# A change to a kernel

A Trainium2 kernel in raw Bass. Each change is traced through the code before it is run; then its result is given, and at the end why.

## The inputs

The reference program's inputs, by name, type and shape:

~~~text
x: float32 [4, 1024, 256]
ctx_1024: float32 [4, 77, 256]
fside_BxS_0: float32 [4, 1024]
mask_BxS2_bk0: bool [4, 77]
L0_xattn_ln_gamma: float32 [256]
L0_xattn_null_kv: float32 [2, 64]
L0_xattn_Wq: float32 [256, 512]
L0_xattn_Wkv: float32 [256, 1024]
L0_xattn_Wo: float32 [512, 256]
L0_xattn_out_gamma: float32 [256]
L0_xattn_w_gate: float32 [256, 8]
L0_xattn_w1: float32 [8, 256, 1024]
L0_xattn_w2: float32 [8, 1024, 256]
L0_ffn_gate_w: float32 [8, 256]
L0_ffn_W1: float32 [8, 256, 1024]
L0_ffn_b1: float32 [8, 1024]
L0_ffn_W2: float32 [8, 1024, 256]
L0_ffn_b2: float32 [8, 256]
L0_ffn_sW1: float32 [256, 1024]
L0_ffn_sb1: float32 [1024]
L0_ffn_sW2: float32 [1024, 256]
L0_ffn_sb2: float32 [256]
~~~

## The kernel

This version passes the check below. Parts that the changes do not touch are left out, as marked.

~~~python
from contextlib import ExitStack
import concourse.bass as bass
from concourse import mybir
F32 = mybir.dt.float32
F32R = mybir.dt.float32r
I32 = mybir.dt.int32
U8 = mybir.dt.uint8
ALU = mybir.AluOpType
ACT = mybir.ActivationFunctionType
AX = mybir.AxisListType
ds = bass.ds
P = 128
B, N, D = 4, 1024, 256
KC = D // P
# ... lines 15 to 21 left out
E = 8
F = 1024
FC = F // P
CAP = 2 * N // E
THRESH = 0.2
T = B * N
# ... lines 28 to 39 stand in the diff
SPARE = 2 * P
S1ROWS = S1 + 2 * T
EPS = 1e-5
FMAX = 3.4028234663852886e38
RSQRT_SEED = 1597463007.0
def build(nc, io):
    with ExitStack() as ctx:
        def sb(name, shape, dt=F32):
            return ctx.enter_context(nc.sbuf_tensor(name, shape, dt))
        def sem(name):
            return ctx.enter_context(nc.semaphore(name))
        bank = [ctx.enter_context(nc.psum_tensor(f"bank{i}", [P, 512], F32)) for i in range(8)]
        xs1 = nc.dram_tensor("xs1", [S1ROWS, RW], F32).ap()
        xs2 = nc.dram_tensor("xs2", [S2, RW], F32).ap()
        xn2 = nc.dram_tensor("xn2", [T, D], F32).ap()
        x2b = nc.dram_tensor("x2b", [T, D], F32).ap()
        acc1 = nc.dram_tensor("acc1", [T + SPARE, D], F32).ap()
        out = io["out"]
        AR = sb("AR", [P, NT, RW])
        ident = sb("ident", [P, P])
# ... lines 60 to 65 left out
        sb2 = sb("sb2", [P, D])
        sb1 = sb("sb1", [P, FC])
        wg2 = sb("wg2", [P, KC, E])
# ... lines 69 to 73 left out
        xn = text + y
# ... lines 75 to 77 left out
        ln = sb("ln", [P, 7, NT])
        LG = sb("LG", [P, NT, E])
        RA = sb("RA", [P, NT, E])
        RB = sb("RB", [P, NT, E])
        rows6 = RB[:, :, 0:6]
# ... lines 83 to 90 left out
        cmp = TO[:].rearrange("p k e j -> p (k e j)")[:, 0:E * NT // 2].rearrange("p (e n) -> p e n", e=E)
        e8 = sb("e8", [P, 5, E])
        OHT = sb("OHT", [P, G2, E])
        oht2 = SCN[:].rearrange("p k e j -> p (k e j)")[:, 0:G2 * E].rearrange("p (t e) -> p t e", e=E)
# ... lines 95 to 100 stand in the diff
            X = sa("X", [P, NT, D])
            area = sa("area", [P, 12288])
            KB = area[:, 0:2496].rearrange("p (b q c) -> p b q c", b=B, q=NQ)
            VB = area[:, 2496:6592].rearrange("p (b q c) -> p b q c", b=B, q=NQ)
            MQ = area[:, 6592:11584].rearrange("p (b k c) -> p b k c", b=B, k=KC)
            VW = sa("VW", [P, B, PC, D])
            area3 = sa("area3", [P, 4712])
            wkv = area3[:, 0:2048].rearrange("p (k n) -> p k n", k=KC)
            wqT = area3[:, 2048:3072].rearrange("p (q n) -> p q n", q=NQ)
            wo = area3[:, 3072:4096].rearrange("p (q n) -> p q n", q=NQ)
            ctxT = area3[:, 4096:4712].rearrange("p (k n) -> p k n", k=KC)
# ... lines 112 to 115 left out
            tT = sa("tT", [P, 2, KC, P])
            aT = sa("aT", [P, 2, KC, P])
# ... lines 118 to 127 left out
            seg1 = sa("seg1", [P, 2 * E * HT])
# ... lines 129 to 131 left out
            gcol = sa("gcol", [P, KC])
# ... lines 133 to 136 left out
            wg1 = sa("wg1", [P, KC, E])
# ... lines 138 to 142 left out
        x_h = [sb(f"x_h{i}", [P, KC, R], F32R) for i in range(2)]
        x_l = [sb(f"x_l{i}", [P, KC, R], F32R) for i in range(2)]
        gel = sb("gel", [P, FC // 2, 2 * R])
        x2 = [raw[:, 2 * i:2 * i + 2, :].rearrange("p q f -> p (q f)").rearrange("p (t d) -> p t d", t=TPB)
# ... lines 147 to 152 stand in the diff
            "kv_ps", "k_ev", "v_ev", "m_ps", "m_ev", "vw_ps", "vw_ev", "maskb_ready"))
        (text_ready, textT_ps, textT_ready, att_ps, z_ready, rstd_ready, tanh_ready, a_ready,
         aT_ps, aT_ready, gate_ps, gate_ready) = (sem(n) for n in (
             "text_ready", "textT_ps", "textT_ready", "att_ps", "z_ready", "rstd_ready", "tanh_ready", "a_ready",
             "aT_ps", "aT_ready", "gate_ps", "gate_ready"))
        text_kept = [sem(f"text_kept{i}") for i in range(2)]
        a_kept = [sem(f"a_kept{i}") for i in range(2)]
        (score_ps, score_ready, max_ready, sub_ready, exp_ready, rec_ready, prob_ready, probT_ps,
         probT_ready) = (sem(n) for n in (
             "score_ps", "score_ready", "max_ready", "sub_ready", "exp_ready", "rec_ready", "prob_ready",
             "probT_ps", "probT_ready"))
        dve_self = sem("dve_self")
        rt_sub, rt_exp, rt_hot, rt_pos, rt_taken, rt_done = (sem(n) for n in (
            "rt_sub", "rt_exp", "rt_hot", "rt_pos", "rt_taken", "rt_done"))
        rows_out, rows_out2 = [sem(f"rows_out{i}") for i in range(2)], sem("rows_out2")
        x_rows = [sem(f"x_rows{i}") for i in range(2)]
        meta_in = [sem(f"meta_in{i}") for i in range(2)]
        b1_in = [sem(f"b1_in{i}") for i in range(2)]
        b2_in = [sem(f"b2_in{i}") for i in range(2)]
        w1_in, w2_in, x_low, h_low, gelu_done = (sem(n) for n in ("w1_in", "w2_in", "x_low", "h_low", "gelu_done"))
        w_high = [sem(f"w{m}_high") for m in (1, 2)]
        w_low = [sem(f"w{m}_low") for m in (1, 2)]
# ... lines 175 to 180 stand in the diff
        y_in = [sem(f"y_in{i}") for i in range(2)]
        xn_out = [sem(f"xn_out{i}") for i in range(4)]
        c_tanh, c_norm, c_bias, cT_ps, cT_ready, cg_ps, cg_ready = (sem(n) for n in (
# ... lines 184 to 189 stand in the diff
        block = ctx.enter_context(nc.Block())
        def rows(dram, g, width=D):
            return dram[ds(g * R, R), 0:width].rearrange("(h p) d -> p h d", p=P)
        def run_steps(eng, step, lo, first, last, hi, chain=None, per=0):
            for s in range(lo, first):
                step(s, s % 2)
            if last > first:
                with eng.Fori(first // 2, last // 2) as i:
                    if chain:
                        chain.enter((i - first // 2) * per)
                    step(2 * i, 0)
                    step(2 * i + 1, 1)
                    if chain:
                        chain.leave((last - first) // 2, per)
            for s in range(last, hi):
                step(s, s % 2)
        def wait_apart(eng, cell, own, n):
            eng.wait_ge(own, n)
            eng.tensor_tensor(cell[:, 1:2], cell[:, 0:1], cell[:, 0:1], ALU.add)
        class Chain:
            def __init__(self, eng, own):
                self.eng, self.own, self.n, self.base = eng, own, 0, 0
            def link(self, ins, scratch=None):
                ins.then_inc(self.own, 1)
                self.n += 1
                if scratch:
                    wait_apart(self.eng, scratch, self.own, self.base + self.n)
                else:
                    self.eng.wait_ge(self.own, self.base + self.n)
            def enter(self, base):
                self.base, self.at = base, self.n
            def leave(self, turns, per):
                assert self.n - self.at == per, (self.n - self.at, per)
                self.n, self.base = self.at + turns * per, 0
        def slots_of(g, par, half):
            return 2 * g - par - (G1 - 2) * half
        def known(s, least):
            return not isinstance(s, int) or s >= least
# ... lines 228 to 230 left out
        def _(sp):
# ... lines 232 to 247 left out
            for b in range(B):
                sp.dma_start(X[:, b * TPB:(b + 1) * TPB, :],
                             io["x"][b * N:(b + 1) * N, :].rearrange("(t p) d -> p t d", p=P)).then_inc(x_in, 16)
            def copy_step(s, par):
                if below(s, NP_):
                    sp.wait_ge(text_ready, s + 1)
                    sp.dma_start(AR[:, ds(2 * s, 2), 0:D], text[par][:]).then_inc(text_kept[par], 16)
                if known(s, 3):
                    sp.wait_ge(a_ready, s - 2)
                    sp.dma_start(AR[:, ds(2 * s - 6, 2), 0:D], act_a[1 - par][:]).then_inc(a_kept[1 - par], 16)
                    sp.dma_start(rows(acc1, s - 3), act_a[1 - par][:]).then_inc(a_kept[1 - par], 16)
            run_steps(sp, copy_step, 0, 4, NP_, NP_ + 3)
            def w1_load(n, e, name):
                if known(n, 1):
                    sp.wait_ge(w_low[0], 2 * n)
                sp.dma_start(raw[:, 0:2, :], io[name][ds(e, 1), :, :].rearrange("o p (k f) -> p (o k) f", k=KC)).then_inc(w1_in, 16)
            def w2_load(n, e, name):
                if known(n, 1):
                    sp.wait_ge(w_low[1], 2 * n)
                sp.dma_start(raw[:, 2:4, :], io[name][ds(e, 1), :, :].rearrange("o p (h f) -> p (o h) f", h=2)).then_inc(w2_in, 16)
            sp.wait_ge(att_ps, NP_)
            w1_load(0, 0, "W1a")
            w2_load(0, 0, "W2a")
            sp.wait_ge(rows_out[0], 16 * 2 * HT)
# ... lines 272 to 275 left out
            def moe1_loads(n, half, following, names):
                for k in range(2):
                    x_load(2 * n + k, k, rows(xs1, slots_of(2 * n + k, k, half)))
                    (w1_load, w2_load)[k](n + 1, following, names[k])
            moe1_loads(0, 0, 1, ("W1a", "W2a"))
            with sp.Fori(1, E - 1) as n:
# ... lines 282 to 306 stand in the diff
                sp.dma_start(y[t][:], rows(x2b, t)).then_inc(y_in[t], 16)
            def shared_store(t, par):
                sp.wait_ge(y_ready, G1 + t + 1)
                sp.dma_start(rows(out, t), y[par][:]).then_inc(shared_out[par], 16)
            x_load(G1 + 2, 0, rows(xn2, 2))
            def shared_step(t, par):
                if below(t, GS - 3):
                    x_load(G1 + t + 3, 1 - par, rows(xn2, t + 3))
                shared_store(t, par)
                sp.wait_ge(shared_out[par], 16 * (t // 2 + 1))
                sp.dma_start(y[par][:], rows(x2b, t + 2)).then_inc(y_in[par], 16)
            run_steps(sp, shared_step, 0, 0, GS - 4, GS - 4)
            sp.wait_ge(rt_done, 3)
            def expert_of(t):
                return sp.value_load(eid[0:1, ds(t, 1)], min_val=0, max_val=E - 1)
            def routed_w1(t, par):
# ... lines 323 to 325 left out
                sp.dma_start(b1b[par][:], io["b1"][ds(e, 1), :, :].rearrange("o p c -> p (o c)")).then_inc(b1_in[par], 16)
                w1_load(SHARED + 1 + t, e, "W1b")
            def routed_w2(t, par):
# ... lines 329 to 332 left out
                sp.dma_start(b2b[par][:], io["b2"][ds(e, 1), :].broadcast_to([P, D])).then_inc(b2_in[par], 16)
# ... lines 334 to 350 left out
            sp.wait_ge(added2, 32 * G2)
# ... lines 352 to 354 left out
        def _(pe):
            mm = nc.tensor.matmul
# ... lines 357 to 386 left out
            pe.wait_ge(m_ev, B * KC)
            pe.wait_ge(vw_ev, B * 3)
            pe.wait_ge(consts, NCONST)
            def count_slots(n, hot, banks):
                pe.wait_ge(rt_hot, n)
                mm(banks[0], upper[:], hot, start=True, stop=True)
                mm(banks[1], ones[:], hot, start=True, stop=True).then_inc(rt_pos, 1)
            def choices(half):
                return OH1[:, half].rearrange("p k j e -> p (k j e)")
            def transposes(dst, src, done):
                for u in range(2):
                    for k in range(KC):
                        last = nc.tensor.transpose(dst[:, (u * KC + k) * P:(u * KC + k + 1) * P],
                                                   src[:, u, k * P:(k + 1) * P], ident[:])
                last.then_inc(done, 1)
# ... lines 402 to 463 left out
            pe.wait_ge(gate_ready, NP_)
# ... lines 465 to 479 left out
            def first_product(g, par, n, wb):
# ... lines 481 to 483 left out
                for j in range(FC // 2):
                    if known(g, 1):
                        pe.wait_ge(h_low, 4 * (g - 1) + j + 1)
                    for c in (2 * j, 2 * j + 1):
                        last = product(bank[1 + j][:, (c % 2) * R:(c % 2 + 1) * R],
                                       lambda k, part: (w_h, w_l)[part][wb][:, k, c * P:(c + 1) * P],
                                       lambda k, part: (x_h, x_l)[part][par][:, k, :], KC)
                    last.then_inc(h_ps, 1)
            def second_product(g, par, n, wb):
# ... lines 493 to 497 left out
                for u in range(2):
                    last = product(bank[5 + par][:, u * D:(u + 1) * D],
                                   lambda c, part: (h_h, h_l)[part][par][:, c, u * P:(u + 1) * P],
# ... lines 501 to 541 stand in the diff
                first_product(g, par, None if known(t, 1) else SHARED, 0)
                if known(t, 1):
                    second_product(g - 1, 1 - par, SHARED if isinstance(t, int) and t == 1 else None, 0)
            x_turn(G1, 0)
# ... lines 546 to 548 left out
            run_steps(pe, shared_step, 2, 2, GS, GS)
            def routed_step(t, par):
                g, n = M2 + t, SHARED + 1 + t
                if below(t, G2 - 1):
# ... lines 553 to 555 left out
            run_steps(pe, routed_step, 0, 2, G2 - 1 - (G2 - 1) % 2, G2)
            second_product(M2 + G2 - 1, (G2 - 1) % 2, SHARED + G2, G2 % 2)
        @block.scalar
        def _(act):
            A_ = nc.scalar.activation
# ... lines 561 to 570 left out
            for n in range(B * 3):
# ... lines 572 to 574 left out
                A_(VW[:, b, c:c + w, :].rearrange("p c d -> p (c d)"), bank[4 + n % 4][:, 0:w * D], ACT.Copy).then_inc(vw_ev, 1)
            act.wait_ge(consts, NCONST)
            act.dma_start(acc1[T:T + SPARE, :].rearrange("(h p) d -> p h d", p=P), fill[:, :, 0:D]).then_inc(filled[0], 16)
            act.dma_start(out[T:T + SPARE, :].rearrange("(h p) d -> p h d", p=P), fill[:, :, 0:D]).then_inc(filled[0], 16)
            def empty_slots(m, dram, tiles, c):
                n = min(FILL, tiles - c * FILL)
                for h in range(2 if n > 0 else 0):
                    act.dma_start(dram[c * FILL * R:(c * FILL + n) * R, :].rearrange("(n h p) c -> h p n c", h=2, p=P)[h],
                                  fill[:, h, :].unsqueeze(1).broadcast_to([P, n, RW])).then_inc(filled[m], 16)
            def att_step(s, par):
# ... lines 585 to 590 left out
                def prob_t(u):
                    act.wait_ge(probT_ps, 2 * (s - 2) + u + 1)
                    A_(pT[u][:, 0:4, :].rearrange("p c n -> p (c n)"), bank[3][:], ACT.Copy)
                    A_(pT[u][:, 4, :], bank[4][:, 0:P], ACT.Copy).then_inc(probT_ready, 1)
                def exps(u):
                    act.wait_ge(sub_ready, 2 * s + u + 1)
                    A_(score[par][u][:, 0:SK], score[par][u][:, 0:SK], ACT.Exp).then_inc(exp_ready, 1)
                if Bs:
                    prob_t(0)
                if G:
# ... lines 601 to 603 left out
                    A_(aT[:].rearrange("p u k n -> p (u k n)"), bank[6][:], ACT.Copy).then_inc(aT_ready, 1)
# ... lines 605 to 613 left out
                if below(s, NP_ - 1):
                    act.wait_ge(textT_ps, s + 2)
                    A_(tT[:].rearrange("p u k n -> p (u k n)"), bank[0][:], ACT.Copy).then_inc(textT_ready, 1)
                if A:
                    exps(1)
            def route_exp(n, logits):
                act.wait_ge(rt_sub, n)
                A_(logits, logits, ACT.Exp).then_inc(rt_exp, 1)
            run_steps(act, att_step, -1, 6, 12, 12)
            route_exp(1, RA[:, 0:HT, :])
            run_steps(act, att_step, 12, 12, 14, NP_ + 4)
            route_exp(2, RA[:, HT:NT, :])
            def x_high(g, par):
# ... lines 627 to 629 left out
                A_(x_h[par][:].rearrange("p k r -> p (k r)"), bank[0][:], ACT.Copy).then_inc(xT_ready, 1)
            def w_part(n, q, wb):
                act.wait_ge((w1_in, w2_in)[q // 2], 16 * (n + 1))
                A_(w_h[wb][:, q, :], raw[:, q, :], ACT.Copy).then_inc(w_high[q // 2], 1)
            def pair_of(buf, par, j):
                return buf[par][:, 2 * j:2 * j + 2, :].rearrange("p c r -> p (c r)")
            for i in range(2):
                act.wait_ge(a_kept[i], 32 * NP_ // 2)
# ... lines 638 to 646 stand in the diff
                        act.wait_ge(y_ps, g - 1)
# ... lines 648 to 677 stand in the diff
                for j in range(FC // 2 + 1):
                    if j < FC // 2:
                        act.wait_ge(h_ps, 4 * g + j + 1)
                        act.wait_ge(h_low, 4 * g - 3 + j)
                        for c in (2 * j, 2 * j + 1):
                            last = A_(gel[:, j, (c % 2) * R:(c % 2 + 1) * R], bank[1 + j][:, (c % 2) * R:(c % 2 + 1) * R],
                                      ACT.Gelu, bias=bias[:, c:c + 1])
                        last.then_inc(gelu_done, 1)
                    if j:
                        act.wait_ge(gelu_done, 4 * (g - G1) + j)
                        A_(pair_of(h_h, par, j - 1), gel[:, j - 1, :], ACT.Copy).then_inc(h_ready, 1)
            def shared_step(t, par):
                x_high(G1 + t + 1, 1 - par)
                hidden(G1 + t, par, sb1)
            x_high(G1, 0)
            run_steps(act, shared_step, 0, 2, GS, GS)
            for q in range(2):
                w_part(SHARED + 1, q, 1)
            def routed_step(t, par):
                g, n = M2 + t, SHARED + 1 + t
                if below(t, G2 - 1):
# ... lines 699 to 701 left out
                if below(t, G2 - 1):
# ... lines 703 to 706 left out
            run_steps(act, routed_step, 0, 2, G2 - 1 - (G2 - 1) % 2, G2)
        @block.vector
        def _(v):
            ve = nc.vector
            chain = Chain(v, dve_self)
            link = chain.link
            scratch = cell_v
            link(ve.memset(cell_v[:], 0.0))
            def rsqrt(r, x, t):
                link(ve.tensor_scalar(t.bitcast(I32), x.bitcast(I32), 1, None, ALU.logical_shift_right))
                link(ve.tensor_scalar(r.bitcast(I32), t.bitcast(I32), -1.0, RSQRT_SEED, ALU.mult, ALU.add))
                for k in range(3):
                    link(ve.scalar_tensor_tensor(t, r, -0.5, r, ALU.mult, ALU.mult))
                    link(ve.tensor_tensor(t, t, x, ALU.mult))
# ... lines 721 to 728 stand in the diff
                link(ve.scalar_tensor_tensor(t_b, t_a, 0.25, t_a, ALU.mult, ALU.mult))
                link(ve.tensor_tensor(t_c, v_e, v_o, ALU.add))
                link(ve.scalar_tensor_tensor(t_a, t_c, 1.0 / D, t_b, ALU.mult, ALU.add))
            def row(rows, t):
                return rows[:, ds(t, 1), :].rearrange("p o d -> p (o d)")
            def normed(t, dst, src):
                return ve.tensor_scalar(dst, src, ln[:, 0, ds(t, 1)], ln[:, 1, ds(t, 1)], ALU.subtract, ALU.mult)
# ... lines 736 to 738 left out
            ve.tensor_scalar(maskb[:, :, 1:NK], mask8[:].rearrange("p (b n) -> p b n", b=B), FMAX, -FMAX, ALU.mult,
                             ALU.add).then_inc(maskb_ready, 1)
            v.wait_ge(kv_ps, 1)
            for q in range(NQ):
# ... lines 743 to 745 left out
                ve.tensor_copy(KB[0:DH, :, q, 0], nullc[0:DH, 0:1].broadcast_to([DH, B]))
                last = ve.tensor_copy(KB[DH:P, :, q, NK], nullc[DH:P, 0:1].broadcast_to([DH, B]))
            last.then_inc(k_ev, 1)
            v.wait_ge(x_in, 16 * B)
            for n in range(B * KC):
# ... lines 751 to 759 left out
            v.wait_ge(m_ev, B * KC)
# ... lines 761 to 784 left out
            def softmax_start(at):
                link(ve.tensor_reduce(col(mx, at), LG[:, at, :], AX.X, ALU.max))
                ve.tensor_tensor(RA[:, at, :], LG[:, at, :], bc(col(mx, at)), ALU.subtract).then_inc(rt_sub, 1)
            def softmax_end(at, n):
                v.wait_ge(rt_exp, n)
                link(ve.tensor_reduce(col(sm, at), RA[:, at, :], AX.X, ALU.add))
                link(ve.reciprocal(col(t0, at), col(sm, at)))
                link(ve.tensor_tensor(RA[:, at, :], RA[:, at, :], bc(col(t0, at)), ALU.mult))
            def gate_weights(at, eps):
                link(ve.scalar_tensor_tensor(col(den, at), col(g1, at), eps, col(g2, at), ALU.add, ALU.add))
# ... lines 795 to 797 left out
            def combine_weights(at, hot1, hot2):
                link(ve.tensor_tensor(RT[:, at, :], hot1, bc(col(w1, at)), ALU.mult))
                link(ve.tensor_tensor(RB[:, at, :], hot2, bc(col(w2, at)), ALU.mult))
                link(ve.tensor_tensor(AR[:, at, D:D + E], RT[:, at, :], RB[:, at, :], ALU.add))
# ... lines 802 to 808 stand in the diff
            def by_batch(a):
                return a.rearrange("p (b j) e -> p b j e", b=HB)
            def route_choices(half):
                at, hot1, hot2 = half_of(half)
                softmax_end(at, half + 1)
                top(at, HT, g1, hot1)
                link(ve.tensor_scalar(RT[:, at, :], hot1, -1.0, 1.0, ALU.mult, ALU.add))
                link(ve.tensor_tensor(RA[:, at, :], RA[:, at, :], RT[:, at, :], ALU.mult))
                top(at, HT, g2, hot2)
# ... lines 818 to 821 left out
            def route_positions(half, before, totals):
                at, hot1, hot2 = half_of(half)
                tot, scan, pos = (a[:].rearrange("p a b c -> p (a b c)")[:, 0:2 * HT * E] for a in (TO, SCN, POS))
                kej = dict(k=2, e=E)
                v.wait_ge(rt_pos, half + 1)
                link(ve.tensor_copy(tot.rearrange("p (k e j) -> p k e j", **kej), totals.rearrange("p (k j e) -> p k e j", **kej)))
                link(ve.tensor_tensor_scan(scan, seg1[:], tot, 0.0, ALU.mult, ALU.add))
                link(ve.tensor_scalar(m1c[:], scan.rearrange("p (k e j) -> p k e j", **kej)[:, 0]
                                      .rearrange("p e (b j) -> p b e j", b=HB)[:, :, :, TPB - 1], float(CAP), None, ALU.min))
# ... lines 831 to 839 left out
            def route_slots(half):
# ... lines 841 to 859 left out
                ve.tensor_copy(T1, T0).then_inc(rt_done, 1)
            def att_step(s, par):
# ... lines 862 to 864 left out
                def mask_and_max(u):
# ... lines 866 to 869 left out
                    for half in range(2):
                        c = slice(half * SK // 2, (half + 1) * SK // 2)
                        last = ve.scalar_tensor_tensor(
# ... lines 873 to 886 left out
                if C:
                    wait_apart(v, scratch, att_ps, s - 2)
# ... lines 889 to 896 left out
                    for u in range(2):
                        last = ve.scalar_tensor_tensor(z[1 - par][:, u, :], bank[5][:, u * D:(u + 1) * D], mv_out[:, u, 0:1],
# ... lines 899 to 926 left out
            v.wait_ge(gate_ready, NP_ // 2)
# ... lines 928 to 935 left out
            v.wait_ge(gate_ready, NP_)
# ... lines 937 to 945 left out
            def moe1_out(g, k, e):
                par = k % 2
                def free():
                    if known(g, 2):
                        v.wait_ge(added1, 32 * (g - 1))
                scale_out(g, par, free, 16 * (g // 2 + 1), lambda u: meta[par][:, u, ds(e, 1)])
# ... lines 952 to 960 left out
                return buf[par][:, 2 * j:2 * j + 2, :].rearrange("p c r -> p (c r)")
            for i in range(2):
                v.wait_ge(a_kept[i], 32 * NP_ // 2)
# ... lines 964 to 970 stand in the diff
                for j in range(FC // 2):
                    v.wait_ge(h_ready, 4 * g + j + 1)
                    ve.scalar_tensor_tensor(pair_of(h_l, k % 2, j), bank[1 + j][:], 0.0,
                                            pair_of(h_h, k % 2, j).bitcast(F32), ALU.max, ALU.subtract).then_inc(h_low, 1)
                for q in (2 * (k % 2), 2 * (k % 2) + 1):
                    w_rest(n + 1, q, 1 - k // 2)
# ... lines 977 to 982 stand in the diff
            route_slots(1)
            moe1_rest(0, 2, 0)
            moe1_rest(0, 3, 0)
            def moe1_sets(i, half):
                for k in range(4):
                    moe1_rest(i, k, half)
            with v.Fori(1, E // 2) as i:
# ... lines 990 to 1003 stand in the diff
                    last = ve.bn_stats(rows6[:, b * TPB + t, :], x2[b % 2][:, t, :])
                link(last)
# ... lines 1006 to 1021 stand in the diff
                    ve.tensor_tensor(pair_of(h_l, par, j), gel[:, j, :], pair_of(h_h, par, j).bitcast(F32),
                                     ALU.subtract).then_inc(h_low, 1)
            def shared_rest(t, par):
                x_rest(G1 + t + 1, 1 - par)
                gelu_rest(G1 + t, par)
# ... lines 1027 to 1029 left out
            x_rest(G1, 0)
            top(every, NT, g1, hot1)
            shared_rest(0, 0)
            link(ve.scalar_tensor_tensor(RA[:], hot1, -2.0, RA[:], ALU.mult, ALU.add))
# ... lines 1034 to 1037 left out
            ve.tensor_tensor(OH[:, 0], OH[:, 0], OH[:, 1], ALU.add).then_inc(rt_hot, 1)
            both, hot1 = OH[:, 0], POS[:, 1]
            def shared_out_step(t, par):
                v.wait_ge(y_ps, G1 + t + 1)
                v.wait_ge(y_in[par], 16 * (t // 2 + 1))
                ve.tensor_tensor(y[par][:], bank[5 + par][:].rearrange("p (u d) -> p u d", u=2), y[par][:],
                                 ALU.add).then_inc(y_ready, 1)
# ... lines 1045 to 1078 left out
            ve.tensor_copy(eid[:], eidf[:]).then_inc(rt_done, 1)
# ... lines 1080 to 1085 left out
            def routed_out(t, par):
                g = M2 + t
                v.wait_ge(meta_in[par], 16 * (G1 // 2 + t // 2 + 1))
# ... lines 1089 to 1118 left out
        def _(pool):
            po = nc.gpsimd
            tiles_done = pool.alloc_register("tiles_done")
            po.memset(area[:, 0:2496], 0.0).then_inc(kb_zero, 1)
            po.memset(area[:, 2496:6592], 0.0).then_inc(kb_zero, 1)
# ... lines 1124 to 1129 left out
            def iota(dst, pattern, base=0, mult=0, wait=False):
                const(po.iota(dst, pattern, base=base, channel_multiplier=mult, allow_small_or_imprecise_dtypes=True), wait)
# ... lines 1132 to 1147 left out
            po.memset(AR[:, :, CID:RW], 0.0).then_inc(kb_zero, 1)
            po.memset(seg1[:], 1.0).then_inc(kb_zero, 1)
# ... lines 1150 to 1152 left out
            def att_step(s, par):
# ... lines 1154 to 1164 left out
                if C:
# ... lines 1166 to 1170 left out
                    po.tensor_tensor(act_a[1 - par][:], z[1 - par][:], AR[:, ds(2 * s - 6, 2), 0:D], ALU.add).then_inc(a_ready, 1)
            def scatter_rows(dram, first, n, done):
                for j in range(first, first + n):
                    for k in range(2):
                        po.indirect_dma_start(dram, bass.IndirectOffsetOnAxis(ap=slot[k][:, j:j + 1], axis=0),
                                              AR[:, j, :], None).then_inc(done, 16)
            run_steps(pool, att_step, 0, 6, NP_, NP_ + 1)
            for i in range(2):
                pool.wait_ge(a_kept[i], 32 * HT // 4)
            pool.wait_ge(rt_done, 1)
            pool.wait_ge(filled[0], 16 * (2 + 2 * -(-G1 // FILL)))
# ... lines 1182 to 1186 left out
            def scatter_add(dram, par, done):
                for u in range(2):
                    po.indirect_dma_start(dram, bass.IndirectOffsetOnAxis(ap=meta[par][:, u, E:E + 1].bitcast(I32), axis=0),
                                          y[par][:, u, :], None, compute_op=ALU.add).then_inc(done, 16)
# ... lines 1191 to 1193 left out
            def tile_step(n, dram, slots, sums, first, done):
                def step(t, par):
                    if known(t, 2):
                        pool.wait_ge(done, 32 * (t - 1))
                    if below(t, n):
                        meta_load(dram, slots(t, par), par)
                    if known(t, 1):
                        pool.reg_mov(tiles_done, first + t)
                        pool.wait_ge(rt_done, 1)
                        pool.wait_ge(y_ready, tiles_done)
                        scatter_add(sums, 1 - par, done)
                return step
            pool.wait_ge(rows_out[0], 16 * 2 * HT)
            for i in range(2):
                pool.wait_ge(a_kept[i], 32 * NP_ // 2)
            step = tile_step(G1, xs1, lambda t, par: slots_of(t, par, 0), acc1, 0, added1)
            step(0, 0)
            step(1, 1)
            pool.wait_ge(rt_done, 2)
            for t in range(2, 10):
                scatter_rows(xs1, HT + 2 * (t - 2), 2, rows_out[1])
                step(t, t % 2)
# ... lines 1216 to 1236 stand in the diff
            pool.wait_ge(rows_out2, 16 * 2 * NT)
            for i in range(2):
                pool.wait_ge(shared_out[i], 16 * GS // 2)
            run_steps(pool, tile_step(G2, xs2, lambda t, par: t, out, M2, added2), 0, 2, G2 - G2 % 2, G2 + 1)
def kernel(x, ctx_1024, fside_BxS_0, mask_BxS2_bk0, L0_xattn_ln_gamma, L0_xattn_null_kv, L0_xattn_Wq, L0_xattn_Wkv,
# ... lines 1242 to 1248 left out
    def w1_rows(w):
        return a(w).reshape(-1, KC, P, F).transpose(0, 2, 1, 3).reshape(-1, P, KC * F)
    def w2_rows(w):
        return a(w).reshape(-1, FC, P, D).transpose(0, 2, 1, 3).reshape(-1, P, FC * D)
    data = {
# ... lines 1254 to 1257 left out
        "ln_g": a(L0_xattn_ln_gamma).reshape(KC, P).T,
# ... lines 1259 to 1274 left out
    arrays, io = {}, {}
    for name, v in data.items():
        v = np.ascontiguousarray(v)
        arrays[f"in_{name}"] = v
        io[name] = nc.dram_tensor(f"in_{name}", v.shape, mybir.dt.from_np(v.dtype), kind="ExternalInput").ap()
    io["out"] = nc.dram_tensor("out_rows", (T + SPARE, D), F32, kind="ExternalOutput").ap()
# ... lines 1281 to 1283 left out
~~~

## The check

Each version is built for the chip and then run in the instruction-level simulator with its race detector on. The run must end, and the outputs must be finite and agree with the reference within bounds. A version can fail by a data race, a semaphore race, a deadlock, NaN or inf, wrong values, a read of memory that it has not written, or a refusal by the build. The simulator fills memory that was never written with NaN and refuses most reads of bytes that still belong to an earlier tile.

## Change 1, to the kernel above

~~~diff
--- before.py
+++ after.py
@@ -28,12 +28,15 @@
 NT = T // P
 NP_ = NT // 2
 HT = NT // 2
+HP = HT // 2
+HB = B // 2
 TPB = N // P
 R = 2 * P
 RW = 272
 CID = D + E
 S1 = E * B * CAP
 G1 = S1 // R
+HG = G1 // 2
 GS = T // R
 G2 = (2 * T + E * (R - 1)) // R
 S2 = G2 * R
@@ -95,6 +98,7 @@
         eidf = sb("eidf", [P, G2])
         eid = sb("eid", [P, G2], I32)
         cell_v = sb("cell_v", [P, 2])
+        cell_a = sb("cell_a", [P, 1])
         with ExitStack() as first:
             def sa(name, shape, dt=F32):
                 return first.enter_context(nc.sbuf_tensor(name, shape, dt))
@@ -147,6 +151,8 @@
               for i in range(2)]
         xnT = [gel[:, i, :].rearrange("p (u k n) -> p u k n", u=2, k=KC) for i in range(2)]
         yb = sb("yb", [P, 2, D])
+        xh = [sb(f"xh{i}", [P, 2, D]) for i in range(2)]
+        xhn = [sb(f"xhn{i}", [P, 2, D]) for i in range(2)]
         x_in, par_in, consts, kb_zero = sem("x_in"), sem("par_in"), sem("consts"), sem("kb_zero")
         filled = [sem(f"filled{m}") for m in range(2)]
         kv_ps, k_ev, v_ev, m_ps, m_ev, vw_ps, vw_ev, maskb_ready = (sem(n) for n in (
@@ -175,6 +181,10 @@
         shared_out = [sem(f"shared_out{i}") for i in range(2)]
         xT_ps, xT_ready, h_ps, h_ready, y_ps, y_ready, added1, added2 = (sem(n) for n in (
             "xT_ps", "xT_ready", "h_ps", "h_ready", "y_ps", "y_ready", "added1", "added2"))
+        o_in = [sem(f"o_in{i}") for i in range(2)]
+        o_out = [sem(f"o_out{i}") for i in range(2)]
+        o_tanh, o_norm, o_bias, oT_ps, oT_ready, og_ps, og_ready = (sem(n) for n in (
+            "o_tanh", "o_norm", "o_bias", "oT_ps", "oT_ready", "og_ps", "og_ready"))
         acc_in = [sem(f"acc_in{b}") for b in range(B)]
         x2_in = [sem(f"x2_in{b}") for b in range(B)]
         x2_kept = [sem(f"x2_kept{b}") for b in range(B)]
@@ -184,6 +194,7 @@
             "c_tanh", "c_norm", "c_bias", "cT_ps", "cT_ready", "cg_ps", "cg_ready"))
         SHARED = 2 * E
         NPAR = 14
+        X2_LINKS = 20
         FILL = 5
         NCONST = 12
         M2 = G1 + GS
@@ -282,25 +293,52 @@
                 moe1_loads(n, 0, n + 1, ("W1a", "W2a"))
             moe1_loads(E - 1, 0, 0, ("W1a", "W2a"))
             sp.wait_ge(rows_out[1], 16 * 2 * HT)
-            with sp.Fori(E, 2 * E - 1) as n:
-                moe1_loads(n, 1, n + 1 - E, ("W1a", "W2a"))
-            moe1_loads(2 * E - 1, 1, 0, ("sW1", "sW2"))
+            def half_load(p):
+                if p >= 2:
+                    sp.wait_ge(oT_ps, p - 1)
+                    sp.wait_ge(o_out[p % 2], 48 * (p // 2))
+                sp.dma_start(xh[p % 2][:], rows(io["x"], p)).then_inc(o_in[p % 2], 16)
+            def half_store(p):
+                sp.wait_ge(o_norm, p + 1)
+                sp.dma_start(rows(xn2, p), xhn[p % 2][:]).then_inc(o_out[p % 2], 16)
+                sp.dma_start(AR[:, 2 * p:2 * p + 2, 0:D], xhn[p % 2][:]).then_inc(o_out[p % 2], 16)
+                sp.wait_ge(o_bias, p + 1)
+                sp.dma_start(rows(x2b, p), xh[p % 2][:]).then_inc(o_out[p % 2], 16)
+            sp.wait_ge(filled[1], 16 * 2 * -(-G2 // FILL))
+            for n in range(E, 2 * E):
+                last = n == 2 * E - 1
+                moe1_loads(n, 1, 0 if last else n + 1 - E, ("sW1", "sW2") if last else ("W1a", "W2a"))
+                if n == E + 1:
+                    sp.wait_ge(added1, 32 * HG)
+                    for b in range(HB):
+                        sp.dma_start(AR[:, b * TPB:(b + 1) * TPB, 0:D],
+                                     acc1[b * N:(b + 1) * N, :].rearrange("(t p) d -> p t d", p=P)).then_inc(acc_in[b], 16)
+                if n >= E + 3:
+                    half_store(n - E - 3)
+                if n >= E + 1:
+                    half_load(n - E - 1)
+            half_store(HP - 3)
+            half_load(HP - 1)
             sp.wait_ge(added1, 32 * G1)
             sp.wait_ge(w_low[1], 2 * SHARED + 2)
-            for b in range(B):
+            for b in range(HB, B):
                 sp.dma_start(AR[:, b * TPB:(b + 1) * TPB, 0:D],
                              acc1[b * N:(b + 1) * N, :].rearrange("(t p) d -> p t d", p=P)).then_inc(acc_in[b], 16)
-                if b < 2:
-                    sp.dma_start(x2[b], io["x"][b * N:(b + 1) * N, :].rearrange("(t p) d -> p t d", p=P)).then_inc(x2_in[b], 16)
-            with sp.Fori(0, B) as b:
+                sp.dma_start(x2[b % 2], io["x"][b * N:(b + 1) * N, :].rearrange("(t p) d -> p t d", p=P)).then_inc(x2_in[b], 16)
+            half_store(HP - 2)
+            half_store(HP - 1)
+            with sp.Fori(0, HB) as b:
                 for k in range(4):
+                    s = HP + 4 * b + k
                     sp.wait_ge(c_norm, 4 * b + k + 1)
-                    sp.dma_start(rows(xn2, 4 * b + k), xn[k][:]).then_inc(xn_out[k], 16)
-                    sp.dma_start(AR[:, ds(8 * b + 2 * k, 2), 0:D], xn[k][:]).then_inc(xn_out[k], 16)
+                    sp.dma_start(rows(xn2, s), xn[k][:]).then_inc(xn_out[k], 16)
+                    sp.dma_start(AR[:, ds(2 * s, 2), 0:D], xn[k][:]).then_inc(xn_out[k], 16)
             for k in range(4):
-                sp.wait_ge(xn_out[k], 32 * B)
-            sp.wait_ge(cT_ps, NP_)
-            for b in range(B):
+                sp.wait_ge(xn_out[k], 32 * HB)
+            for i in range(2):
+                sp.wait_ge(o_out[i], 48 * HP // 2)
+            sp.wait_ge(cT_ps, NP_ - HP)
+            for b in range(HB, B):
                 sp.wait_ge(x2_kept[b], 16)
             for t in range(2):
                 x_load(G1 + t, t, rows(xn2, t))
@@ -501,41 +539,59 @@
                                    lambda c, part: (w_h, w_l)[part][wb][:, 2 + c // 4, (c % 4) * D:(c % 4 + 1) * D], FC)
                 last.then_inc(y_ps, 1)
             x_turn(0, 0)
-            def moe1_sets(i):
+            def half_turn(p, par):
+                pe.wait_ge(o_norm, p + 1)
+                pe.wait_ge(og_ready, p + 1)
+                transposes(bank[7], xhn[par], oT_ps)
+            def half_gate(p):
+                pe.wait_ge(oT_ready, p + 1)
+                for u in range(2):
+                    for k in range(KC):
+                        last = mm(bank[7][:, u * E:(u + 1) * E], xnT[0][:, u, k, :], wg2[:, k, :],
+                                  start=(k == 0), stop=(k == KC - 1))
+                last.then_inc(og_ps, 1)
+            def moe1_sets(i, x2_too=False):
                 for k in range(4):
                     g, n = 4 * i + k, 2 * i + k // 2
                     if below(g, G1 - 1):
                         x_turn(g + 1, (k + 1) % 2)
                     first_product(g, k % 2, n if k % 2 == 0 else None, k // 2)
+                    p = 2 * i - E - 2 + k // 2
+                    if x2_too and k % 2 == 0:
+                        half_turn(p, k // 2)
                     if known(g, 1):
                         second_product(g - 1, (k - 1) % 2, n if k % 2 else None, (k - 1) % 4 // 2)
+                    if x2_too and k % 2 == 0:
+                        half_gate(p)
             moe1_sets(0)
-            with pe.Fori(1, E - 1) as i:
+            with pe.Fori(1, E // 2 + 1) as i:
                 moe1_sets(i)
-            moe1_sets(E - 1)
+            with pe.Fori(E // 2 + 1, E - 1) as i:
+                moe1_sets(i, True)
+            moe1_sets(E - 1, True)
             second_product(G1 - 1, 1, None, 1)
+            for p in (HP - 2, HP - 1):
+                half_turn(p, p % 2)
+                half_gate(p)
             def x2_gate(s, par):
                 pe.wait_ge(cT_ready, s + 1)
                 if known(s, 1):
                     pe.wait_ge(cg_ready, s)
+                else:
+                    pe.wait_ge(og_ready, HP + 1)
                 for u in range(2):
                     for k in range(KC):
                         last = mm(bank[7][:, u * E:(u + 1) * E], xnT[par][:, u, k, :], wg2[:, k, :],
                                   start=(k == 0), stop=(k == KC - 1))
                 last.then_inc(cg_ps, 1)
-            def x2_batch(b):
-                for k in range(4):
-                    s = 4 * b + k
-                    pe.wait_ge(c_norm, s + 1)
-                    if known(s, 1):
-                        pe.wait_ge(cT_ready, s)
-                    transposes(bank[0] if k % 2 == 0 else bank[6], xn[k], cT_ps)
-                    if known(s, 1):
-                        x2_gate(s - 1, 1 - k % 2)
-            x2_batch(0)
-            with pe.Fori(1, B) as b:
-                x2_batch(b)
-            x2_gate(NP_ - 1, 1)
+            for s in range(NP_ - HP):
+                pe.wait_ge(c_norm, s + 1)
+                if s:
+                    pe.wait_ge(cT_ready, s)
+                transposes(bank[0] if s % 2 == 0 else bank[6], xn[s % 4], cT_ps)
+                if s:
+                    x2_gate(s - 1, 1 - s % 2)
+            x2_gate(NP_ - HP - 1, 1)
             def shared_step(t, par):
                 g = G1 + t
                 x_turn(g + 1, 1 - par)
@@ -638,9 +694,24 @@
             for q in range(4):
                 w_part(0, q, 0)
             x_high(0, 0)
-            def moe1_sets(i):
+            def half_tanh(p):
+                for b in range(HB):
+                    act.wait_ge(acc_in[b], 16)
+                A_(AR[:, ds(2 * p, 2), 0:D], AR[:, ds(2 * p, 2), 0:D], ACT.Tanh).then_inc(o_tanh, 1)
+            def half_logits(p):
+                act.wait_ge(og_ps, p + 1)
+                A_(LG[:, ds(2 * p, 2), :], bank[7][:, 0:2 * E].rearrange("p (u e) -> p u e", u=2), ACT.Copy).then_inc(og_ready, 1)
+            def half_turned(p):
+                act.wait_ge(oT_ps, p + 1)
+                A_(xnT[0].rearrange("p u k n -> p (u k n)"), bank[7][:], ACT.Copy).then_inc(oT_ready, 1)
+            def moe1_sets(i, x2_from=4):
                 for k in range(4):
                     g, n = 4 * i + k, 2 * i + k // 2
+                    p = 2 * i - E - 2 + (k + 1) // 2
+                    if k % 2 and k >= x2_from:
+                        if known(p, 1):
+                            half_logits(p - 1)
+                        half_tanh(p)
                     if below(g, G1 - 1):
                         x_high(g + 1, (k + 1) % 2)
                     if known(g, 2):
@@ -648,30 +719,39 @@
                     for j in range(FC // 2):
                         act.wait_ge(h_ps, 4 * g + j + 1)
                         A_(pair_of(h_h, k % 2, j), bank[1 + j][:], ACT.Relu).then_inc(h_ready, 1)
+                    if k % 2 == 0 and k >= x2_from:
+                        half_turned(p)
                     for q in (2 * (k % 2), 2 * (k % 2) + 1):
                         w_part(n + 1, q, 1 - k // 2)
             moe1_sets(0)
-            with act.Fori(1, E - 1) as i:
+            with act.Fori(1, E // 2) as i:
                 moe1_sets(i)
-            moe1_sets(E - 1)
+            act.wait_ge(rt_done, 2)
+            A_(cell_a[:], ident[:, 0:1], ACT.Copy).then_inc(og_ready, 1)
+            moe1_sets(E // 2, 3)
+            with act.Fori(E // 2 + 1, E - 1) as i:
+                moe1_sets(i, 0)
+            moe1_sets(E - 1, 0)
+            half_turned(HP - 2)
+            half_logits(HP - 2)
+            half_tanh(HP - 1)
+            half_turned(HP - 1)
+            half_logits(HP - 1)
             def x2_tanh(b):
                 act.wait_ge(acc_in[b], 16)
                 A_(AR[:, b * TPB:(b + 1) * TPB, 0:D], AR[:, b * TPB:(b + 1) * TPB, 0:D], ACT.Tanh).then_inc(c_tanh, 1)
             def x2_logits(s):
                 act.wait_ge(cg_ps, s + 1)
-                A_(LG[:, ds(2 * s, 2), :], bank[7][:, 0:2 * E].rearrange("p (u e) -> p u e", u=2), ACT.Copy).then_inc(cg_ready, 1)
-            def x2_step(s, par):
+                A_(LG[:, HT + 2 * s:HT + 2 * s + 2, :], bank[7][:, 0:2 * E].rearrange("p (u e) -> p u e", u=2),
+                   ACT.Copy).then_inc(cg_ready, 1)
+            for b in range(HB, B):
+                x2_tanh(b)
+            for s in range(NP_ - HP):
                 act.wait_ge(cT_ps, s + 1)
-                A_(xnT[par][:].rearrange("p u k n -> p (u k n)"), bank[0 if par == 0 else 6][:], ACT.Copy).then_inc(cT_ready, 1)
-                if known(s, 1):
+                A_(xnT[s % 2].rearrange("p u k n -> p (u k n)"), bank[0 if s % 2 == 0 else 6][:], ACT.Copy).then_inc(cT_ready, 1)
+                if s:
                     x2_logits(s - 1)
-            x2_tanh(0)
-            for b in range(B):
-                if b < B - 1:
-                    x2_tanh(b + 1)
-                first = b * TPB // 2
-                run_steps(act, x2_step, first, max(first, 2), first + TPB // 2, first + TPB // 2)
-            x2_logits(NP_ - 1)
+            x2_logits(NP_ - HP - 1)
             route_exp(3, RA[:])
             def hidden(g, par, bias):
                 act.wait_ge(y_ps, g - 1)
@@ -721,8 +801,8 @@
                     link(ve.scalar_tensor_tensor(r, t, 1.5, r, ALU.add, ALU.mult))
             mean, r1, rsc, t_a, t_b, t_c, t_d = (ln[:, i, :] for i in range(7))
             def row_stats(t, n):
-                mean, _, _, t_a, t_b, t_c, _ = (ln[:, i, t:t + n] for i in range(7))
-                m_e, v_e, m_o, v_o = (rows6[:, t:t + n, i] for i in (1, 2, 4, 5))
+                mean, _, _, t_a, t_b, t_c, _ = (ln[:, i, ds(t, n)] for i in range(7))
+                m_e, v_e, m_o, v_o = (rows6[:, ds(t, n), i] for i in (1, 2, 4, 5))
                 link(ve.tensor_tensor(t_a, m_e, m_o, ALU.subtract))
                 link(ve.tensor_tensor(t_b, m_e, m_o, ALU.add))
                 link(ve.tensor_scalar(mean, t_b, 0.5, None, ALU.mult))
@@ -802,7 +882,6 @@
             def pick(at, dst, hot, src):
                 link(ve.tensor_tensor(RT[:, at, :], hot, src, ALU.mult))
                 link(ve.tensor_reduce(col(dst, at), RT[:, at, :], AX.X, ALU.add))
-            HB = B // 2
             every = slice(0, NT)
             def half_of(half):
                 return slice(half * HT, (half + 1) * HT), OH1[:, half, 0], OH1[:, half, 1]
@@ -964,7 +1043,21 @@
             for q in range(4):
                 w_rest(0, q, 0)
             x_rest(0, 0)
-            def moe1_rest(i, k, half):
+            def half_rows(p, par):
+                v.wait_ge(o_tanh, p + 1)
+                v.wait_ge(o_in[par], 16 * (p // 2 + 1))
+                link(ve.tensor_tensor(xh[par][:], xh[par][:], AR[:, ds(2 * p, 2), 0:D], ALU.add), scratch)
+                for u in range(2):
+                    last = ve.bn_stats(rows6[:, ds(2 * p + u, 1), :].rearrange("p o d -> p (o d)"), xh[par][:, u, :])
+                link(last)
+                row_stats(2 * p, 2)
+                at = ds(2 * p, 2)
+                link(ve.tensor_scalar(ln[:, 4, at], ln[:, 3, at], EPS, None, ALU.add))
+                rsqrt(ln[:, 1, at], ln[:, 4, at], ln[:, 5, at])
+                for u in range(2):
+                    last = normed(2 * p + u, xhn[par][:, u, :], xh[par][:, u, :])
+                last.then_inc(o_norm, 1)
+            def moe1_rest(i, k, half, x2_too=False):
                 g, n = 4 * i + k, 2 * i + k // 2
                 if below(g, G1 - 1):
                     x_rest(g + 1, (k + 1) % 2)
@@ -977,6 +1070,8 @@
                 if known(g, 1):
                     e = n - (1 - k % 2) - E * half
                     moe1_out(g - 1, (k - 1) % 2, e)
+                if x2_too:
+                    half_rows(2 * i - E - 1 + k // 2, 1 - k // 2)
             moe1_rest(0, 0, 0)
             route_positions(1, bank[7][:, 0:2 * HT * E], bank[7][:, 2 * HT * E:4 * HT * E])
             moe1_rest(0, 1, 0)
@@ -990,14 +1085,20 @@
                 moe1_sets(i, 0)
             moe1_rest(E // 2, 0, 0)
             for k in range(1, 4):
-                moe1_rest(E // 2, k, 1)
+                moe1_rest(E // 2, k, 1, k == 3)
+            def x2_sets(i):
+                for k in range(4):
+                    moe1_rest(i, k, 1, k % 2 == 1)
             with v.Fori(E // 2 + 1, E - 1) as i:
-                moe1_sets(i, 1)
-            moe1_sets(E - 1, 1)
+                chain.enter((i - (E // 2 + 1)) * 2 * X2_LINKS)
+                x2_sets(i)
+                chain.leave(E // 2 - 2, 2 * X2_LINKS)
+            x2_sets(E - 1)
             moe1_out(G1 - 1, 1, E - 1)
+            half_rows(HP - 1, 1)
             def x2_batch(b):
                 at = slice(b * TPB, (b + 1) * TPB)
-                v.wait_ge(c_tanh, b + 1)
+                v.wait_ge(c_tanh, b - HB + 1)
                 v.wait_ge(x2_in[b], 16)
                 link(ve.tensor_tensor(x2[b % 2], x2[b % 2], AR[:, at, 0:D], ALU.add))
                 for t in range(TPB):
@@ -1006,16 +1107,17 @@
                 row_stats(b * TPB, TPB)
                 link(ve.tensor_scalar(t_b[:, at], t_a[:, at], EPS, None, ALU.add))
                 rsqrt(r1[:, at], t_b[:, at], t_c[:, at])
-            for b in range(B):
+            for b in range(HB, B):
                 x2_batch(b)
                 for k in range(4):
-                    if b:
-                        v.wait_ge(cT_ps, 4 * (b - 1) + k + 1)
-                        v.wait_ge(xn_out[k], 32 * b)
+                    if b > HB:
+                        v.wait_ge(cT_ps, k + 1)
+                        v.wait_ge(xn_out[k], 32)
                     for u in range(2):
                         last = normed(8 * b + 2 * k + u, xn[k][:, u, :], x2[b % 2][:, 2 * k + u, :])
                     last.then_inc(c_norm, 1)
-            v.wait_ge(cg_ready, NP_)
+            v.wait_ge(cg_ready, NP_ - HP)
+            v.wait_ge(og_ready, HP + 1)
             def gelu_rest(g, par):
                 for j in range(FC // 2):
                     v.wait_ge(h_ready, 4 * g + j + 1)
@@ -1216,21 +1318,28 @@
             run_steps(pool, step, 10, 10, G1 // 2, G1 // 2)
             pool.wait_ge(rows_out[1], 16 * 2 * HT)
             step = tile_step(G1, xs1, lambda t, par: slots_of(t, par, 1), acc1, 0, added1)
-            run_steps(pool, step, G1 // 2, G1 // 2, G1, G1 + 1)
+            def half_bias(p, par):
+                pool.wait_ge(o_norm, p + 1)
+                po.tensor_tensor(xh[par][:], xh[par][:], sb2[:].unsqueeze(1).broadcast_to([P, 2, D]), ALU.add).then_inc(o_bias, 1)
+            run_steps(pool, step, HG, HG, HG + 4, HG + 5)
+            def four_steps(i):
+                for k in range(1, 5):
+                    step(4 * i + k, k % 2)
+                    if k % 2:
+                        half_bias(2 * i - HP - 2 + k // 2, k // 2)
+            with pool.Fori(HG // 4 + 1, G1 // 4 - 1) as i:
+                four_steps(i)
+            four_steps(G1 // 4 - 1)
             pool.wait_ge(added1, 32 * G1)
-            def x2_bias(s, b):
-                pool.wait_ge(c_norm, s + 1)
-                xp = x2[b % 2][:, ds(2 * s - b * TPB, 2), :]
-                po.tensor_tensor(xp, xp, sb2[:].unsqueeze(1).broadcast_to([P, 2, D]), ALU.add).then_inc(c_bias, 1)
-            for b in range(B):
-                first = b * TPB // 2
-                run_steps(pool, lambda s, par: x2_bias(s, b), first, first, first + TPB // 2, first + TPB // 2)
-                pool.wait_ge(c_bias, first + TPB // 2)
+            half_bias(HP - 2, 0)
+            half_bias(HP - 1, 1)
+            for b in range(HB, B):
+                for k in range(4):
+                    pool.wait_ge(c_norm, 4 * (b - HB) + k + 1)
+                    xp = x2[b % 2][:, 2 * k:2 * k + 2, :]
+                    po.tensor_tensor(xp, xp, sb2[:].unsqueeze(1).broadcast_to([P, 2, D]), ALU.add).then_inc(c_bias, 1)
+                pool.wait_ge(c_bias, 4 * (b - HB) + 4)
                 po.dma_start(x2b[b * N:(b + 1) * N, :].rearrange("(t p) d -> p t d", p=P), x2[b % 2]).then_inc(x2_kept[b], 16)
-                if b < 2:
-                    pool.wait_ge(x2_kept[b], 16)
-                    po.dma_start(x2[b % 2], io["x"][(b + 2) * N:(b + 3) * N, :].rearrange("(t p) d -> p t d", p=P))\
-                      .then_inc(x2_in[b + 2], 16)
             pool.wait_ge(rt_done, 3)
             pool.wait_ge(filled[1], 16 * 2 * -(-G2 // FILL))
             scatter_rows(xs2, 0, NT, rows_out2)
~~~

### Trace

1. Hunks in diff order.
   - Constants HP=8, HB=2, HG=16, beside NT=32, NP_=16, HT=16, G1=32, GS=16, G2=39.
   - `cell_a`, `xh[2]`, `xhn[2]` (2 KiB per partition each) and 11 semaphores are added, with X2_LINKS=20.
   - SP: the second-half expert loop is unrolled, with `half_load`/`half_store` for pairs 0 to 7. Batches 0 and 1 of `acc1` are loaded at n=9; later code handles batches 2 and 3.
   - PE: `half_turn`/`half_gate` on bank 7 and `xnT[0]`. ACT: `half_tanh`, `half_turned`, `half_logits`.
   - DVE: `row_stats` by `ds`, `half_rows`, chained in a loop. Pool: `half_bias` in `four_steps`.

2. Early read of `acc1`. SP waits `added1, 32 * HG` = 512. Can tile 16 fill that count early? Step t waits `32 * (t - 1)` before it issues tile t-1, so tile 16 is issued at step 17 after 512. The count is exact.
   Can later adds touch rows 0 to 2047? `slots_of(16,0,1)` = 2, `slots_of(17,1,1)` = 3, `slots_of(18,0,1)` = 6. With S1 = E*B*CAP each expert has four 256-row tiles, one per batch, so half 1 holds batches 2 and 3. By this layout the adds go to other rows or spare rows; the lines filling the index are left out.

3. `AR[:, 0:16, 0:D]` is overwritten at n=9. Its earlier reader is the half 0 scatter, and SP has passed `rows_out[0], 16 * 2 * HT`. Batches 2 and 3 come after `rows_out[1]`. Closed.

4. New buffers over the freed first-stage memory. `xh` is first written by SP at n=9, after `rows_out[1]`, which Pool starts after `rt_done` 2, hence after DVE's positions and slots. The fill DMAs are the remaining reader, and `sp.wait_ge(filled[1], 16 * 2 * -(-G2 // FILL))` = 256 matches Pool's own wait. The space total cannot be formed; growth is about 8 KiB.

5. ACT trips, p = 2i-10+(k+1)//2.
   - i=4, from 3: k=3 gives `half_tanh(0)`.
   - i=5: k=0 turned 0; k=1 logits 0, tanh 1; k=2 turned 1; k=3 logits 1, tanh 2.
   - i=7: turned 4; logits 4, tanh 5; turned 5; logits 5, tanh 6. The tail does turned 6, logits 6, tanh 7, turned 7, logits 7. Every pair occurs once.
   PE: p = 2i-10+k//2 gives 0,1 at i=5, 4,5 at i=7, then 6 and 7. DVE: p=0 at i=4 k=3; i=5 gives 1 and 2; i=7 gives 5 and 6; then 7. Parities `1 - k // 2` agree. Pool: `four_steps(5)` does steps 21 to 24 and biases 0 and 1; i=7 does steps 29 to 32 and biases 4 and 5; then 6 and 7.

6. Bank 7. DVE reads position totals from it first. ACT waits `rt_done, 2`, then the `cell_a` copy makes `og_ready` 1, and `half_turn(0)` needs 1. Later `half_turn(p)` needs p+1, which is the cell plus logits 0 to p-1. `half_gate(p)` waits `oT_ready, p + 1`, so the copy out of bank 7 has finished before logits overwrite it. Closed for bank collisions.
   `xnT[0]` lies in `gel`, idle in this phase. `half_turned(p)` follows `half_logits(p-1)`, which waited for the gate matmuls. Closed.

7. `xh`/`xhn` reuse. `half_load(p)` waits `oT_ps, p - 1` and `o_out[p % 2], 48 * (p // 2)`: PE has read `xhn` of pair p-2 and all three stores have landed. DVE writes `xhn` only after `o_in`, so it inherits both. Bias waits `o_norm`, and the `x2b` store waits `o_bias`. Each parity sees four pairs, 192 = `48 * HP // 2`. Closed.

8. Is there a cycle? DVE needs x tile 24 at tile 23, and SP issues it at n=12, behind `half_store(0)` and `half_load(2)`. That store needs `o_bias` 1, from Pool after step 21, which needs `y_ready` 21, from `moe1_out(20)` at DVE tile 21, placed before `half_rows(1)`. Tile 21 needs x 22 and weight 11, both issued before that store. Closed.
   At n=15 `half_store(4)` needs step 29, hence `moe1_out(28)` at tile 29; `half_load(6)` then feeds `half_rows(6)` at tile 31. Afterwards `half_store(5)` needs step 31, hence `moe1_out(30)`, which precedes `half_rows(6)` in the same call. `half_load(7)` is issued before the wait for `added1` 1024.
   ACT's first tanh, at tile 19, needs tile 15's add, whose output comes at DVE tile 16. PE tile 20 waits in `half_gate(0)` for ACT's copy, which follows that tile's Relu and needs only `half_turn(0)`. No cycle.

9. Chain count. Does `half_rows` make 20 links? Add 1, `bn_stats` 1, `row_stats` 6, epsilon 1, `rsqrt` 2+3*3=11: total 20. Two per trip give 40, and `leave(E // 2 - 2, 40)` matches trips i=5 and 6. Base (i-5)*40 is right for both.
   The body of `scale_out` is left out; the builder assert would catch a link there.

10. `rows6`, `ln`, `LG`. DVE's route work of both halves on RB and its earlier work on `ln` precede `half_rows`. ACT's LG writes follow `rt_done` 2. `half_rows` keeps mean in `ln` 0 and the root in `ln` 1, which `normed` reads; scratch 4 and 5 match `row_stats`. Both `bn_stats` precede the linked one in DVE order.

11. Later half. DVE batches 2 and 3 wait `c_tanh` 1 and 2, which ACT issues for batches 2 and 3. `xn[2]` and `xn[3]` are `y`: `c_tanh` follows `acc_in`, which follows `added1` 1024, so the adds have read `y`. Batch 3 waits `cT_ps, k + 1` and `xn_out[k], 32`. Banks 0 and 6 alternate under `cT_ready, s`; bank 6's last read, `moe1_out(31)`, precedes `c_norm`.
   `x2_gate(0)` needs `og_ready` 9 = cell + 8, and DVE waits `cg_ready` 8 and `og_ready` 9.
   `x2_in[2]` and `x2_in[3]` come from SP after `w_low[1]` 34, so `raw` is free. SP waits `x2_kept` only for 2 and 3, which Pool increments. Printed lines show no other wait on `x2_kept[0]` or `[1]`.

12. `xn2`, AR and `x2b` of pairs 0 to 7 are read after SP's `o_out` waits of 192; Pool's scatter into `xs2` follows `rt_done` 3, which lies behind the shared tiles loaded after those waits. Closed.

13. Legality. Pool's `half_bias` uses SBUF only; ACT and PE use PSUM legally. Register-held slices with `bitcast` in `rsqrt`, and the one-row rearrange of `rows6`, are the newest operand forms. `ds` slices and that rearrange occur in printed helpers, but acceptance by the builder cannot be shown fully.

14. Weighing: no fault was found. The riskiest access is the reload of `xh` while `xhn` of the same parity is still in use, closed by `sp.wait_ge(o_out[p % 2], 48 * (p // 2))` with the `oT_ps` wait. The remaining doubt is space and the dynamic operand forms. The forecast is a pass.

Verdict before the run: it passes the check (chance of passing: 80 in 100).

### Result

The version passed the check.

## Why change 1 passed

A near version failed with a data race:

~~~text
RaceCondition: Single-core race (core 0)
WRITE(xh1) without proper synchronization with prior op READ(fill) that updates filled1 to 208, but this WRITE only waited on filled1 >= 0. Both are SDMA packets (numbered per (queue, engine) ring, over the whole run, in the order their producers registered them): prior is packets on HWDGE queue of Activation (qActDynamicHW) engines 0,1,2,3,4,5,6,7,8,9,10,11,12,13,14,15 (#28 on engine 0); current is packets on HWDGE queue of SP (qSPDynamicHW) engines 0,1,2,3,4,5,6,7,8,9,10,11,12,13,14,15 (#115 on engine 0): different DMA queues, and nothing but a waited semaphore orders packets across queues.  [cut]
[cut]
~~~

From that version to this one:

~~~diff
--- before.py
+++ after.py
@@ -305,4 +305,5 @@
                 sp.wait_ge(o_bias, p + 1)
                 sp.dma_start(rows(x2b, p), xh[p % 2][:]).then_inc(o_out[p % 2], 16)
+            sp.wait_ge(filled[1], 16 * 2 * -(-G2 // FILL))
             for n in range(E, 2 * E):
                 last = n == 2 * E - 1
~~~

The version could most easily have broken where `xh` and `xhn` take over memory of the first stage. The message shows that `xh1` shares bytes with `fill`. `empty_slots` reads `fill` in DMAs on the Activation queue, and those for m=1 raise `filled[1]`. Without the added line, the last SP wait before the new loop is on `rows_out[1]`; Pool waits for `filled[0]` before its first scatter, and its own `filled[1]` wait comes only after the half-bias work.

The new version therefore puts `sp.wait_ge(filled[1], 16 * 2 * -(-G2 // FILL))` before the loop that calls `half_load`. With G2=39 and FILL=5 this is 256, the full count of 8 groups of two DMAs. The near version lacks just this line. Its message names the write of `xh1` by the SP queue against a read of `fill` that brings `filled1` to 208, the 13th of 16 DMAs, with SP having waited on `filled1 >= 0`.

The deciding rule stands in the message: only a waited semaphore orders packets across DMA queues. The Trainium skill's DMA page agrees that nothing orders DMAs on different queues except the completion semaphore. Before the change `xh` did not exist.

On a chip. No chip run of this version is shown, and a pass in the simulator leaves that open.

The trace in hindsight. Step 4 decided it: it named the fill DMAs as the remaining reader and closed them with the 256 wait, the line whose absence raced. Step 10 is false in "Both `bn_stats` precede the linked one": there are two per pair, `link(last)` links the second, so one precedes it. Step 14 names the reload of `xh` as the riskiest access; the near version broke at the first load over `fill` instead. The pass settles step 13's operand forms and the space doubt. Step 2 leaned on left-out index lines, and step 9 on the left-out body of `scale_out`; the simulator run found no fault there.

To carry over. When a change adds buffers that reuse freed memory, list every DMA that still reads the old bytes and find, before the first write, the wait on its full completion count: on the writing queue, or on an engine whose later signal the writing queue waits for.
